# A change to a kernel

A Trainium2 kernel in raw Bass. Each change is traced through the code before it is run; then its result is given, and at the end why.

## The inputs

From the reference program:

~~~python
kernel_name = 'mk_cond_seq_d2_seqx_r4_d7c5d6'
~~~

The reference program's inputs, by name, type and shape:

~~~text
x: float32 [64, 64, 512]
itok_B_17_1546: int32 [64]
itok_B_1_2: int32 [64]
_lenS: int32 [64]
L0_cond_Wq: float32 [512, 512]
L0_cond_Wk: float32 [512, 512]
L0_cond_Wv: float32 [512, 512]
L0_cond_Wp: float32 [512, 512]
L0_cond_bp: float32 [512]
L0_cond_cW1: float32 [512, 2048]
L0_cond_cb1: float32 [2048]
L0_cond_cW2: float32 [2048, 512]
L0_cond_cb2: float32 [512]
L0_cond_mW1: float32 [1024, 2048]
L0_cond_mb1: float32 [2048]
L0_cond_mW2: float32 [2048, 512]
L0_cond_mb2: float32 [512]
L1_cond_W_down: float32 [3, 512, 256]
L1_cond_b_down: float32 [3, 256]
L1_cond_W_up: float32 [3, 256, 512]
L1_cond_b_up: float32 [3, 512]
L1_cond_gamma: float32 [3, 512]
L1_cond_beta: float32 [3, 512]
~~~

## The kernel

This version passes the check below. Parts that the changes do not touch are left out, as marked.

~~~python
from contextlib import ExitStack
import concourse.bass as bass
from concourse import mybir
P = 128
F32 = mybir.dt.float32
F32R = mybir.dt.float32r
I32 = mybir.dt.int32
ALU = mybir.AluOpType
ACT = mybir.ActivationFunctionType
AX_X = mybir.AxisListType.X
B, S, D = 64, 64, 512
H = 4 * D
# ... lines 13 to 16 left out
DC = D // P
JH = H // P
NP = TOK // P
# ... lines 20 to 45 left out
def program(nc, xT, xk, w1c, w1m, w2c, w2m, wqT, wkT, wvT, wp, bias, target, role,
# ... lines 47 to 51 left out
    with ctx:
# ... lines 53 to 77 left out
        pe_ = sb("p_exp", [P, P])
# ... lines 79 to 96 left out
            before = sb("before", [B, B], on=sorting)
# ... lines 98 to 200 left out
        s_mm, s_sum, mx_s, nmx_s, exp_s = sem("scores_mm"), sem("scores_summed"), sem("row_max"), sem("neg_max"), sem("exp_done")
        rinv_s, pn_s = sem("row_inverse"), sem("p_normalised")
# ... lines 203 to 473 left out
        def _(act):
# ... lines 475 to 494 left out
                    act.wait_ge(wa_out, DC if i < DC else 2 * DC)
                    src = wr[:, i, :] if i < DC else h1_tile[:, OB[i - DC], :]
                else:
                    k = i % 6
                    act.wait_ge(wa_in[k], 16 * (2 * s - 1 + i // 6 if k < 2 else s))
                    src = wr[:, k, :]
                ring_hi(ring_a(s, i), src, slice(0, D))
            def split_q(Q, k):
                cols = width(Q // NQ)
                if k in (0, 4, 5):
                    act.wait_ge(raw_in, raw_done(Q))
                else:
                    act.wait_ge(sums_s, 4 * Q + {1: 2, 2: 1, 3: 3, 6: 4}[k])
                ring_hi(ring_q(Q, k), wr[:, FORM[k], cols], cols)
            def split_next(Q, k):
                s, r = divmod(Q, 2 * NQ)
                if r < 2 * NQ - 1:
                    split_q(Q + 1, k)
                elif s + 1 < NS:
                    split_a(s + 1, k)
            def split_w2(Q, j):
                act.wait_ge(w2_loaded[j], 16 * (Q + 1))
                if Q and j == 0:
                    act.wait_ge(t2_half, Q)
                elif Q:
                    act.wait_ge(t2_mm, 4 * Q)
                nc.scalar.copy(w2_hi[:, j, :], w2_st[:, j, :]).then_inc(w2_hi_s, 1)
            def copy_p1(Q):
                act.wait_ge(prod[P1], Q + 1)
                nc.scalar.copy(pc[:, Q % 2, :], GB[Q // NQ % 2][0][:]).then_inc(p1_s, 1)
            def gelu(Q, which):
                gi = 4 * Q + which
                g, q = divmod(Q, NQ)
                if q == 0 and which in (C11, C21):
                    act.wait_ge(form_lo, NF * (g + 1))
                if q == 0 and g % 2 == 0 and g:
                    act.wait_ge(*((z2_stored, 8 * g) if which in (C11, C21) else (z1_stored, 8 * g)))
                if gi >= 2:
                    act.wait_ge(hlo_s, gi - 1)
                if which == C11:
                    act.wait_ge(prod[P2], Q + 1)
                else:
                    act.wait_ge(sum_s, 5 * Q + {C22: 3, C21: 4, C12: 5}[which])
                if Q:
                    act.wait_ge(*((t1_mm, Q) if which in (C11, C21) else (t2_mm, 4 * Q)))
                bias = bcol((MB1 if g % 2 else CB1) + q + (NQ if which in (C21, C22) else 0))
                src = hidden_src(Q, which)
                nc.scalar.activation(hidden_dst(which)[0], src, ACT.Gelu, bias=bias)
                nc.scalar.activation(half_f32(gi), src, ACT.Gelu, bias=bias).then_inc(gelu_s, 1)
            def form(g, i):
                s = g // 2
                if i in DIFF:
                    act.wait_ge(diff_s, 8 * g + DIFF[i] + 1)
                elif i in (4, 8):
                    n = 2 if i == 4 else 4
                    act.wait_ge(*((part_s, 4 * (2 * NQ * s + NQ - 1) + n) if g % 2 else (f2_s, DC * s + n)))
                else:
                    act.wait_ge(c1_s, DC * s + i + 1)
                nc.scalar.copy(forms[g % 2][:, i, 0, :], place(i)).then_inc(form_hi, 1)
            def quad(Q):
                q = Q % NQ
                if q:
                    for j in range(2):
                        split_w2(Q - 1, j)
                    copy_p1(Q)
                split_q(Q, P3)
                if q:
                    gelu(Q - 1, C22)
                    gelu(Q - 1, C12)
                for k in range(3):
                    split_next(Q, k)
                gelu(Q, C11)
                split_next(Q, 3)
                gelu(Q, C21)
                split_next(Q, 4)
                split_next(Q, 5)
            def tail(Q):
                for j in range(2):
                    split_w2(Q, j)
                gelu(Q, C22)
# ... lines 575 to 580 stand in the diff
                                               accum_out=rs[r, :])
                ins.then_inc(exp_s, 1)
            def normalise_p(m):
                act.wait_ge(rinv_s, m + 1)
                nc.scalar.activation(pn[:], pe_[:], ACT.Copy, scale=rinv[:, 0:1]).then_inc(pn_s, 1)
            def split_xk(m):
                act.wait_ge(xk_loaded[m % 2], 16 * (m // 2 + 1))
                if m:
                    act.wait_ge(y_mm, 2 * m)
                nc.scalar.copy(xk_hi[:], xk_st[:, m % 2, :]).then_inc(xk_hi_s, 1)
            def split_pt(m):
                act.wait_ge(pt_mm, m + 1)
                nc.scalar.copy(pt_hl[:, 0], pt_part(s_bank(m))).then_inc(pt_hi_s, 1)
            def split_y(m, h):
                p = m % NP
                act.wait_ge(y_mm, m * 2 + h + 1)
                nc.scalar.copy(ys[m // NP % 2][:, 0, 2 * h:2 * h + 2, p * P:(p + 1) * P],
                               y_parts(v_bank(m, h))[:, :, 0]).then_inc(y_hi_s, 1)
            def query(s, i):
                act.wait_ge(proj_mm, 4 * DC * s + i + 1)
                nc.scalar.copy(ts[i // DC][:, 0, i % DC, :], Y[i % 2][:]).then_inc(t_hi_s, 1)
            def attended1(s, j):
                act.wait_ge(proj_mm, 4 * DC * s + 2 * DC + j + 1)
                if s and j == 0:
                    act.wait_ge(z1_ready, DC * s)
                    act.wait_ge(hlo_s, 8 * NQ * s)
                if s and j == 2:
                    act.wait_ge(z2_s, DC * s)
                bias = bcol(BP + OB[j])
                nc.scalar.activation(a_form[:, j, 0, :], Y[j % 2][:], ACT.Identity, bias=bias).then_inc(form_hi, 1)
                nc.scalar.activation(f1[:, OB[j], :], Y[j % 2][:], ACT.Identity, bias=bias).then_inc(f1_s, 1)
            def attended2(s, j):
                act.wait_ge(proj_mm, 4 * DC * s + 3 * DC + j + 1)
                if s and j == 0:
                    act.wait_ge(z2_ready, DC * s)
                nc.scalar.activation(f2[:, OB[j], :], Y[j][:], ACT.Identity, bias=bcol(BP + OB[j])).then_inc(f2_s, 1)
            def attention(s):
                m0, Q = 2 * NP * s, 2 * NQ * s
                for c in range(DC):
                    query(s, c)
                    if c == 1:
                        split_x(2 * s + 1)
                softmax(m0)
                normalise_p(m0)
# ... lines 625 to 650 stand in the diff
                    if p in (4, 5):
                        split_q(Q, p - 4)
                attended2(s, 0)
                split_q(Q, 2)
                attended2(s, 1)
                for i in (4, 5, 6):
                    form(2 * s, i)
                attended2(s, 2)
                split_q(Q, 3)
                split_q(Q, 4)
                form(2 * s, 7)
                attended2(s, 3)
                for i in range(8, 11):
                    form(2 * s, i)
                split_q(Q, 5)
                copy_p1(Q)
                for i in range(11, NF):
                    form(2 * s, i)
            def stage_c(s):
                for q in range(NQ):
                    quad(2 * NQ * s + q)
                Q = 2 * NQ * s + NQ
                tail(Q - 1)
                for i in range(9):
                    form(2 * s + 1, i)
                copy_p1(Q)
                for i in range(9, NF):
                    form(2 * s + 1, i)
            def stage_m(s):
                for q in range(NQ, 2 * NQ):
                    quad(2 * NQ * s + q)
                tail(2 * NQ * s + 2 * NQ - 1)
            def split_l1():
                act.wait_ge(prod[P3], 2 * NQ * NS)
                for load, w in ((0, wd_hi), (1, wu_hi)):
                    act.wait_ge(l1_loaded[load], 16)
                    for j in range(R):
                        nc.scalar.copy(w[:, j].rearrange("p k n -> p (k n)"), l1_st[:, j, :]).then_inc(l1_hi, 1)
            def split_z(n, u):
                if isinstance(n, int) and n < 2:
                    act.wait_ge(l1_lo, 2 * R)
                    act.wait_ge(bu_loaded, 16 * R)
                    act.wait_ge(sorted_s, 3)
                slot = u % 4
                act.wait_ge(zl[slot], (n - slot) * 8 + 32)
                src = zs[:, slot].rearrange("p k c s -> p c k s")
                nc.scalar.copy(z_hi[:, u % 2].rearrange("p c (k s) -> p c k s", k=2), src).then_inc(zh_s, 1)
                r = act.value_load(role_t[0:1, bass.ds(n, 1)], min_val=0, max_val=R - 1)
                for c in range(DC):
                    ins = nc.scalar.activation(zf[:, slot, c, :].rearrange("p (k s) -> p k s", k=2), src[:, c],
                                               ACT.Identity, bias=bucol[:, bass.ds(r, 1), c])
                ins.then_inc(zf_s, 1)
            split_x(0)
            for j in (1, 3):
                act.wait_ge(wa_mm, j + 1)
                nc.scalar.copy(wr[:, 0:DC, j * P:(j + 1) * P],
                               X[j][:].rearrange("p (j n) -> p j n", j=DC)).then_inc(wa_out, 1)
            for i in range(DC):
                split_a(0, i)
            for j in (1, 3):
                act.wait_ge(wa_mm, DC + j + 1)
                nc.scalar.copy(h1_tile[:, :, j * P:(j + 1) * P],
                               Y[j][:].rearrange("p (j n) -> p j n", j=DC)).then_inc(wa_out, 1)
            for i in (4, 5):
                split_a(0, i)
            act.wait_ge(zero_p, 1)
            act.wait_ge(const_in, 32)
            for s in range(NS):
                attention(s)
                if s == 0:
                    act.wait_ge(row_in, 2 * R * 16)
                    act.wait_ge(sorted_s, 3)
                    act.wait_ge(wa_stored[1], 16)
                stage_c(s)
                stage_m(s)
                if s + 1 < NS:
                    split_x(2 * s + 2)
            split_l1()
            for n in range(2):
                split_z(n, n)
# ... lines 731 to 749 left out
        def _(dve):
# ... lines 751 to 980 left out
                for j in range(2):
                    split_w2(Q, j)
                hidden_lo(Q, C22)
                hidden_lo(Q, C12)
            def row_max(m):
                dve.wait_ge(s_mm, m + 1)
                parts = s_parts(s_bank(m)).rearrange("p h n -> p n h")
                for k in range(2):
                    r = slice(k * S, (k + 1) * S)
                    ins = nc.vector.reduce_sum(s_sb[r, :], parts[r, r, :], AX_X)
                ins.then_inc(s_sum, 1)
                dve.wait_ge(s_sum, m + 1)
                nc.vector.reduce_max(mx[:], s_sb[:], AX_X).then_inc(mx_s, 1)
                dve.wait_ge(mx_s, m + 1)
                nc.vector.tensor_scalar(nmx[:], mx[:], -SCALE, None, ALU.mult).then_inc(nmx_s, 1)
            def inverse(m):
                dve.wait_ge(exp_s, m + 1)
                nc.vector.reciprocal(rinv[:], rs[:]).then_inc(rinv_s, 1)
            def split_xk(m):
                dve.wait_ge(xk_hi_s, m + 1)
                nc.vector.tensor_tensor(xk_lo[:], xk_st[:, m % 2, :], f32(xk_hi[:]),
                                        ALU.subtract).then_inc(xk_lo_s, 1)
            def split_pt(m):
                dve.wait_ge(pt_hi_s, m + 1)
                nc.vector.tensor_tensor(pt_hl[:, 1], pt_part(s_bank(m)), f32(pt_hl[:, 0]),
                                        ALU.subtract).then_inc(pt_lo_s, 1)
            def split_y(m):
                p = m % NP
                y = ys[m // NP % 2]
                for h in range(2):
                    part_ = (slice(None), slice(2 * h, 2 * h + 2), slice(p * P, (p + 1) * P))
                    dve.wait_ge(y_hi_s, m * 2 + h + 1)
                    nc.vector.tensor_tensor(y[:, 1][part_], y_parts(v_bank(m, h))[:, :, 0], f32(y[:, 0][part_]),
                                            ALU.subtract).then_inc(y_rest, 1)
                for h in range(2):
                    part_ = (slice(None), slice(2 * h, 2 * h + 2), slice(p * P, (p + 1) * P))
                    dve.wait_ge(y_rest, m * 2 + h + 1)
                    nc.vector.tensor_tensor(y[:, 1][part_], y_parts(v_bank(m, h))[:, :, 1], f32(y[:, 1][part_]),
                                            ALU.add).then_inc(y_lo_s, 1)
            def query(s, i):
                dve.wait_ge(t_hi_s, 2 * DC * s + i + 1)
                t = ts[i // DC]
                nc.vector.tensor_tensor(t[:, 1, i % DC, :], Y[i % 2][:], f32(t[:, 0, i % DC, :]),
                                        ALU.subtract).then_inc(t_lo_s, 1)
            def attended1(s, j):
                dve.wait_ge(form_hi, 2 * NF * s + j + 1)
                dve.wait_ge(f1_s, DC * s + j + 1)
                nc.vector.scalar_tensor_tensor(out=a_form[:, j, 1, :], in0=Y[j % 2][:], scalar=bcol(BP + OB[j]),
                                               in1=f32(a_form[:, j, 0, :]), op0=ALU.add,
                                               op1=ALU.subtract).then_inc(form_lo, 1)
            def rest(s, c):
                if c == 0:
                    dve.wait_ge(zr_in, 16 * (s + 1))
                    dve.wait_ge(zc_in, 16 * (s + 1))
                nc.vector.tensor_tensor(zr[:, c, :], zr[:, c, :], zc[:, c, :], ALU.add).then_inc(rest_s, 1)
            def z1_sum(s, c):
                dve.wait_ge(t1_mm, 2 * NQ * (s + 1))
                dve.wait_ge(rest_s, DC * s + c + 1)
                nc.vector.scalar_tensor_tensor(out=zr[:, c, :], in0=TB[1][c][:], scalar=bcol(MB2 + c),
                                               in1=zr[:, c, :], op0=ALU.add, op1=ALU.add).then_inc(z1_s, 1)
            def z1_clip(s, c):
                if c == 0:
                    dve.wait_ge(t2_mm, 8 * NQ * (s + 1))
                dve.wait_ge(z1_s, DC * s + c + 1)
                nc.vector.tensor_scalar(zb1[:, :, c, :], batches(zr[:, c, :]), 0.0, 1.0,
                                        ALU.max, ALU.min).then_inc(z1_ready, 1)
            def z2_sum(s, c):
                if c == 0:
                    dve.wait_ge(zc2_in, 16 * (s + 1))
                dve.wait_ge(part_s, 8 * NQ * (s + 1))
                nc.vector.tensor_tensor(f2[:, c, :], f2[:, c, :], zc[:, c, :], ALU.add).then_inc(z2_s, 1)
            def z2_clip(s, c):
                dve.wait_ge(z2_s, DC * s + c + 1)
                nc.vector.tensor_scalar(zb2[:, :, c, :], batches(f2[:, c, :]), 0.0, 1.0,
                                        ALU.max, ALU.min).then_inc(z2_ready, 1)
            def attention(s):
                m0, Q, g = 2 * NP * s, 2 * NQ * s, 2 * s
                for c in range(DC):
                    query(s, c)
                    if c:
                        split_x(2 * s + 1, c - 1)
# ... lines 1062 to 1089 stand in the diff
                    if p == 3:
# ... lines 1091 to 1101 stand in the diff
                difference(g, 6)
                form(g, 5)
                difference(g, 7)
                form(g, 6)
                split_q(Q, 3)
                split_q(Q, 4)
                form(g, 7)
                difference(g, 9)
                form(g, 8)
                difference(g, 10)
                form(g, 9)
                difference(g, 11)
                form(g, 10)
                split_q(Q, 5)
                difference(g, 12)
                form(g, 11)
                difference(g, 13)
                form(g, 12)
                form(g, 13)
            def stage_c(s):
                for q in range(NQ):
                    quad(2 * NQ * s + q)
                Q, g = 2 * NQ * s + NQ - 1, 2 * s + 1
                tail(Q)
                for i in range(DC):
                    cms1(s, i)
                for i in range(DC):
                    form(g, i)
                for i in range(DC):
                    part(Q, i)
                difference(g, 5)
                form(g, 4)
                difference(g, 6)
                form(g, 5)
                difference(g, 7)
                form(g, 6)
                difference(g, 9)
                form(g, 7)
                form(g, 8)
                difference(g, 10)
                form(g, 9)
                difference(g, 11)
                form(g, 10)
                difference(g, 12)
                form(g, 11)
                difference(g, 13)
                form(g, 12)
                form(g, 13)
            def stage_m(s):
                for q in range(NQ, 2 * NQ):
                    quad(2 * NQ * s + q)
                tail(2 * NQ * s + 2 * NQ - 1)
            def split_l1(load):
                w_hi, w_lo = ((wd_hi, wd_lo), (wu_hi, wu_lo))[load]
                for r in range(R):
                    dve.wait_ge(l1_hi, R * load + r + 1)
                    nc.vector.tensor_tensor(w_lo[:, r].rearrange("p k n -> p (k n)"), l1_st[:, r, :],
                                            f32(w_hi[:, r]).rearrange("p k n -> p (k n)"),
                                            ALU.subtract).then_inc(l1_lo, 1)
            def split_z(n, u):
                dve.wait_ge(zh_s, n + 1)
                pair = (slice(None), u % 2)
                nc.vector.tensor_tensor(z_lo[pair].rearrange("p c (k s) -> p c k s", k=2),
                                        zs[:, u % 4].rearrange("p k c s -> p c k s"),
                                        f32(z_hi[pair]).rearrange("p c (k s) -> p c k s", k=2),
                                        ALU.subtract).then_inc(zl_s, 1)
            sort_groups()
            for j in (0, 2):
                dve.wait_ge(wa_mm, j + 1)
                nc.vector.tensor_copy(wr[:, 0:DC, j * P:(j + 1) * P],
                                      X[j][:].rearrange("p (j n) -> p j n", j=DC)).then_inc(wa_out, 1)
            for c in range(DC):
                split_x(0, c)
            for i in range(DC):
                split_a(0, i)
            sort_halves()
            sort_slots()
            for j in (0, 2):
                dve.wait_ge(wa_mm, DC + j + 1)
                nc.vector.tensor_copy(h1_tile[:, :, j * P:(j + 1) * P],
# ... lines 1182 to 1252 left out
            for c in range(DC):
                z2_sum(s, c)
            unit(2, 2, True, True, False)
            for c in range(DC):
                z2_clip(s, c)
# ... lines 1258 to 1273 left out
        def _(pe):
# ... lines 1275 to 1312 left out
            def query(s, i, ks=range(DC)):
                if ks[0] == 0:
                    if s == 0 and i < 2:
                        pe.wait_ge(wa_out, 2 * DC)
                    elif i < 2:
                        pe.wait_ge(part_s, 8 * NQ * s - 3 + i)
                    else:
                        pe.wait_ge(t_lo_s, 2 * DC * s + i - 1)
                    pe.wait_ge(x_lo_s, 2 * DC * s + DC * (i // DC + 1))
                project(Y[i % 2], ring_a(s, i % DC), xs[i // DC], ks)
            def attended1(s, j, ks=range(DC)):
                if ks[0] == 0:
                    if j < 2:
                        pe.wait_ge(t_lo_s, 2 * DC * s + 2 * DC - 1 + j)
                    else:
                        pe.wait_ge(form_lo, 2 * NF * s + j - 1)
                        pe.wait_ge(f1_s, DC * s + j - 1)
                m = 2 * NP * s + NP
                project(Y[j % 2], ring_a(s, DC + j), y1, ks, lambda k: pe.wait_ge(y_lo_s, 2 * m - (k < 2)))
# ... lines 1332 to 1355 left out
            def turn_p(m):
                pe.wait_ge(pn_s, m + 1)
# ... lines 1358 to 1370 left out
            def attention(s):
                m0 = 2 * NP * s
                for c in range(DC):
                    query(s, c)
                scores(m0)
                query(s, DC)
                scores(m0 + 1)
                for p in range(NP):
                    m = m0 + p
                    turn_p(m)
                    for c, k in query2_step(p):
                        query(s, DC + c, (k,))
# ... lines 1383 to 1387 left out
                for p in range(NP, 2 * NP):
                    m, j = m0 + p, p - NP
                    if p == NP:
                        attended1(s, j)
                    turn_p(m)
                    if NP < p < 2 * NP - 1:
                        attended1(s, j)
                    if p + 2 < 2 * NP:
                        scores(m + 2)
                    if p == 2 * NP - 1:
                        attended1(s, j, (0, 1))
                    values(m)
                attended1(s, DC - 1, (2, 3))
# ... lines 1401 to 1621 left out
~~~

## The check

Each version is built for the chip and then run in the instruction-level simulator with its race detector on. The run must end, and the outputs must be finite and agree with the reference within bounds. A version can fail by a data race, a semaphore race, a deadlock, NaN or inf, wrong values, a read of memory that it has not written, or a refusal by the build. The simulator fills memory that was never written with NaN and refuses most reads of bytes that still belong to an earlier tile.

## Change 1, to the kernel above

~~~diff
--- before.py
+++ after.py
@@ -575,6 +575,8 @@
                 gelu(Q, C12)
             def softmax(m):
                 act.wait_ge(nmx_s, m + 1)
+                if m:
+                    act.wait_ge(pn_s, m)
                 for k in range(2):
                     r = slice(k * S, (k + 1) * S)
                     ins = nc.scalar.activation(pe_[r, r], s_sb[r, :], ACT.Exp, bias=nmx[r, :], scale=SCALE,
@@ -625,26 +627,26 @@
                 query(s, DC)
                 for p in range(2 * NP):
                     m = m0 + p
+                    split_xk(m)
                     if p == NP:
-                        attended1(s, 0)
-                    split_xk(m)
+                        softmax(m + 1)
                     split_pt(m)
+                    if p + 1 < 2 * NP and p not in (NP - 1, NP):
+                        softmax(m + 1)
                     if p and p != NP:
                         for h in range(2):
                             split_y(m - 1, h)
-                    if p == NP - 1:
+                    if p + 1 < 2 * NP and p != NP - 1:
+                        normalise_p(m + 1)
+                    if 0 < p < NP:
                         query(s, DC + p)
+                    if p in (NP - 1, 2 * NP - 1):
                         for h in range(2):
                             split_y(m, h)
-                    if p + 1 < 2 * NP:
+                    if p == NP - 1:
                         softmax(m + 1)
                         normalise_p(m + 1)
-                    if 0 < p < NP - 1:
-                        query(s, DC + p)
-                    if p > NP:
-                        if p == 2 * NP - 1:
-                            for h in range(2):
-                                split_y(m, h)
+                    if p >= NP:
                         attended1(s, p - NP)
                     if p in (0, 2):
                         split_a(s, 6 + p // 2)
@@ -1062,28 +1064,32 @@
                     if s:
                         z1_clip(s - 1, c)
                 split_x(2 * s + 1, DC - 1)
+                if s:
+                    z2_sum(s - 1, 0)
+                    z2_sum(s - 1, 1)
                 row_max(m0)
                 inverse(m0)
                 query(s, DC)
                 for p in range(2 * NP):
                     m = m0 + p
+                    if p + 1 < 2 * NP and p != NP - 1:
+                        row_max(m + 1)
+                    split_xk(m)
                     if p == NP:
-                        attended1(s, 0)
-                    split_xk(m)
+                        inverse(m + 1)
                     split_pt(m)
+                    if p + 1 < 2 * NP and p not in (NP - 1, NP):
+                        inverse(m + 1)
                     if p and p != NP:
                         split_y(m - 1)
+                    if 0 < p < NP:
+                        query(s, DC + p)
+                    if p in (NP - 1, 2 * NP - 1):
+                        split_y(m)
                     if p == NP - 1:
-                        query(s, DC + p)
-                        split_y(m)
-                    if p + 1 < 2 * NP:
                         row_max(m + 1)
                         inverse(m + 1)
-                    if 0 < p < NP - 1:
-                        query(s, DC + p)
-                    if p > NP:
-                        if p == 2 * NP - 1:
-                            split_y(m)
+                    if p >= NP:
                         attended1(s, p - NP)
                     if p in (0, 2):
                         split_a(s, 6 + p // 2)
@@ -1091,11 +1097,10 @@
                         weight_sums(Q)
                     if p in (4, 5):
                         split_q(Q, p - 4)
-                    if s and p in (1, 2):
-                        z2_sum(s - 1, 2 * p - 2)
-                        z2_sum(s - 1, 2 * p - 1)
-                    if s and p in (3, 4, 5, 6):
-                        z2_clip(s - 1, p - 3)
+                    if s and p < 2:
+                        z2_sum(s - 1, 2 + p)
+                    if s and p in (1, 2, 4, 5):
+                        z2_clip(s - 1, (1, 2, 4, 5).index(p))
                 split_q(Q, 2)
                 difference(g, 5)
                 form(g, 4)
~~~

### Trace

1. The diff in order.
   - ACT `softmax(m)`: adds `act.wait_ge(pn_s, m)` for m > 0. Touches `pe_`, `rs`, `pn_s`.
   - ACT `attention`: `softmax(m+1)` moves ahead of `split_y(m-1)` and, at p == NP, ahead of `split_pt`. `normalise_p(m+1)` moves ahead of the query. `attended1(s, 0)` moves from the head of p == NP to its end.
   - DVE `attention`: `row_max(m+1)` moves to the head of the iteration (except p = NP-1), and `inverse(m+1)` goes next to `split_pt`. `attended1(0)` moves to the end of p == NP.
   - DVE: `z2_sum(s-1, 0)` and `(s-1, 1)` move before `row_max(m0)`; sums 2 and 3 are at p = 0, 1. `z2_clip` is at p = 1, 2, 4, 5. Touches `f2`, `zc`, `zb2`, `z2_s`, `z2_ready`.
   - PE is unchanged.

2. Size of the loops. `query(s, DC + p)` for p below NP ends at 2·DC-1 and `attended1(s, p - NP)` ends at DC-1, with DC = 4. So NP = 4 and p runs 0 to 7.

3. Does each item still run once, in index order? Queries DC+1..DC+3 run at p = 1, 2, 3 on both engines. `split_y`: p=1 gives 0, p=2 gives 1, p=3 gives 2 and 3, p=5 gives 4, p=6 gives 5, p=7 gives 6 and 7. Softmax: p=0 gives 1, p=1 gives 2, p=2 gives 3, p=3 gives 4 (late block), p=4 gives 5 (before `split_pt`), p=5 and 6 give 6 and 7. `attended1` 0..3 run at p = 4..7. `z2_sum`: 0, 1, then 2, 3. `z2_clip`: p=1→0, 2→1, 4→2, 5→3. Every constant used as a count keeps its meaning.

4. Can `softmax(m+1)` overwrite `pe_` while `normalise_p(m)` reads it? Both are on ACT. The new wait `pn_s >= m`, called with m+1, asks for m+1 increments, which is the completion of `normalise_p(m)`. That call is earlier on ACT in every iteration, so the wait can be met. Closed.

5. `rs`: `softmax(m+1)` writes it through `accum_out`, and DVE `inverse(m)` reads it. `inverse(m)` raises `rinv_s`, `normalise_p(m)` waits for it, and `pn_s` follows. `rinv`: `inverse(m+1)` waits `exp_s >= m+2`, raised by a softmax that waited for `normalise_p(m)`, the last reader. Ordered both ways.

6. `s_sb`, `mx`, `nmx`: DVE now writes them in `row_max(m+1)` at the head of p. The last readers of `s_sb` and `nmx` are the Exp instructions of `softmax(m)`; `mx` is read only by DVE's own `tensor_scalar` that writes `nmx`, which `softmax(m)` waits for. `inverse(m)` waits `exp_s >= m+1` and stands earlier on DVE: before the loop for m0, in iteration p-1 for p ≥ 1, in the late block of p=3 for m0+4, and inside p=4 for m0+5 ahead of `row_max(m0+6)`. Closed by `dve.wait_ge(exp_s, m + 1)`.

7. `pn`: `normalise_p(m+1)` writes it and PE `turn_p(m)` reads it. `split_pt(m)` on ACT waits `pt_mm >= m+1` and precedes `normalise_p(m+1)` at every p, including p = 3 and p = 4. Closed.

8. Deadlock: does `row_max(m+1)` at the head need something produced later in the same DVE iteration? At p=0 it needs `scores(m0+1)`, which PE issues before the loop, after `query(s, DC)`. That query needs `t_lo_s >= 8s+3` and `x_lo_s >= 8s+8`, both from DVE lines before the loop. At p=5, `scores(m0+6)` comes from PE's p=4, after `turn_p(m0+4)`, and any bank reuse there needs the transposed-P split of m0+3, done on DVE in p=3. At p=6, `scores(m0+7)` is likewise from PE's p=5, behind `attended1(s, 1)`, whose waits include `t_lo_s` 8s+8 and `y_lo_s`. All are earlier on DVE.

9. For p = 1, 2 and 4 the PE lines issuing scores m0+2 to m0+5 are left out. `scores(m0+1)` stands before the loop and the later loop runs two ahead, and m0+5 must be issued before the p=4 body since that body issues m0+6. In the old order `row_max(m+1)` also preceded `query(s, DC+p)`, so that dependence does not change for p = 1, 2. At p=3 the late placement is kept, after query 7 and `split_y`.

10. Iteration p=4 across engines. ACT: `split_xk(4)` (needs values 3), `softmax(5)` (needs `row_max(5)`, first on DVE), `split_pt(4)`, `normalise_p(5)`, `attended1(0)`. DVE: `row_max(5)`, `split_xk(4)`, `inverse(5)`, `split_pt(4)`, `attended1(0)`. `inverse(5)` before DVE `split_pt` needs the Exp that ACT issues before its own `split_pt`. No cycle.

11. Does the late `attended1(0)` starve PE? PE `attended1(2)` at p=6 waits `form_lo >= 2·NF·s+1` and `f1_s`, delivered at the end of p=4. `attended1(3)` at p=7 needs the one from p=5. PE `attended1(1)` uses `Y[1]`, while `Y[0]` is held for the late readers until those waits. At p=5 the ACT/DVE `attended1(1)` needs PE behind `turn_p(5)`, whose `pn` comes from ACT p=4. Satisfied.

12. PSUM bank conflict: DVE `row_max(m+1)` may now run beside ACT `split_pt(m)` and PE `turn_p(m)`. The Trainium skill says two engines on one bank and quadrant collide, reads included. The banks are `s_bank(m+1)` and `s_bank(m)`. Their definition is left out, but scores for m and m+1 are both outstanding before `turn_p(m)`, which indicates separate banks for neighbours.

13. V banks: ACT `split_y(m-1)` still precedes `normalise_p(m+1)`, hence `turn_p(m+1)`. DVE `split_y(m-1)` still precedes the next iteration's `split_pt`. Any order that `values` draws from these chains is kept.

14. `z2_sum` earlier: it waits `zc2_in` and `part_s >= 8·NQ·s`. No `part` call stands in `attention`, so the parts are earlier DVE work. Is the `zc` load free of anything DVE does after this point? The loading queue is left out; the older reader `rest` and `z1_sum` come earlier. `z2_clip(c)` waits `z2_s`, with all sums it needs before it. ACT waits `z2_s >= DC*s` at `attended1` j = 2 (p=6) and `z2_ready` in `attended2`, both met. For `zb2` written two iterations sooner, hidden-state reads are finished by the full `part_s` count, and the `z2_stored` wait in `gelu` guards the reverse direction.

15. Weighing. No operand, shape or allocation changes, and every moved access keeps an ordering chain. The riskiest new access is the Exp write of `pe_` and `rs` ahead of the old order, closed by `act.wait_ge(pn_s, m)`. The residue is the unseen bank map and the unseen load of `zc`. The forecast is that the version passes.

Verdict before the run: it passes the check (chance of passing: 83 in 100).

### Result

The version passed the check. It also gave the right result on a Trainium2 chip.

## Why change 1 passed

A near version failed with a data race:

~~~text
RaceCondition: Single-core race (core 0)
WRITE(p_exp) without proper synchronization with prior op READ(p_exp) which is Activation instruction #75, but this WRITE is only synchronized with Activation instructions through #74.
Prior Instruction I-2100 : ACT Activation wait:S[row_inverse]>=5 out=[dt.float32@p_norm_set:[[128, 128], [1, 128]]] in=[dt.float32@p_exp_set:[[128, 128], [1, 128]], 0, dt.float32@rinv_set:[[1, 128], [1, 1]], 0] func=ActivationFunctionType.Copy  update:S[p_normalised]++1
[cut]
~~~

From that version to this one:

~~~diff
--- before.py
+++ after.py
@@ -576,4 +576,6 @@
             def softmax(m):
                 act.wait_ge(nmx_s, m + 1)
+                if m:
+                    act.wait_ge(pn_s, m)
                 for k in range(2):
                     r = slice(k * S, (k + 1) * S)
@@ -1062,6 +1064,8 @@
                     if s:
                         z1_clip(s - 1, c)
-                        z2_sum(s - 1, c)
                 split_x(2 * s + 1, DC - 1)
+                if s:
+                    z2_sum(s - 1, 0)
+                    z2_sum(s - 1, 1)
                 row_max(m0)
                 inverse(m0)
@@ -1094,4 +1098,6 @@
                     if p in (4, 5):
                         split_q(Q, p - 4)
+                    if s and p < 2:
+                        z2_sum(s - 1, 2 + p)
                     if s and p in (1, 2, 4, 5):
                         z2_clip(s - 1, (1, 2, 4, 5).index(p))
~~~

The delicate place is p == NP. There ACT issues `softmax(m + 1)` before `split_pt(m)`, while at every other p it comes after. In the starting kernel `split_pt(m)` always stood first: it waits `pt_mm >= m + 1`, PE's `turn_p(m)` waits `pn_s >= m + 1`, and `pn_s` is raised by `normalise_p(m)`, the last reader of `pe_`. So Exp could not overwrite `pe_` early.

With the call moved, that chain comes too late. ACT runs `normalise_p(4)` at the end of p = 3, then `split_xk(4)`, then `softmax(5)`. `nmx_s >= 6` comes from `row_max(5)`, which does not depend on that read. The message fits: the unordered read of `p_exp` waits `S[row_inverse]>=5`, hence `normalise_p(4)`. The writer is not printed; it is likely the Exp of `softmax(5)`. `act.wait_ge(pn_s, m)`, called with 5, asks for five increments and so for that completion.

The rule, from the message, is that issue order on ACT does not by itself order a write after an earlier read for this checker. The Trainium skill calls ACT's queue strict FIFO and reports stale same-engine read-after-write; it does not settle this write-after-read on a chip. The near version on a chip: not run.

The trace in hindsight. The forecast was right. Step 4 decided it with the `pn_s` wait, though it did not say that only p == NP loses the `split_pt(m)` chain.

Step 1 is false: "`normalise_p(m+1)` moves ahead of the query". At p = 1, 2 it already stood ahead, and at p = 3 it still follows. Step 14 is false twice. "the older reader `rest` and `z1_sum`": `z1_sum` reads `TB[1]` and `zr`, not `zc`. "written two iterations sooner" holds for clips 0 and 1 only; clips 2 and 3 move from p = 5, 6 to p = 4, 5.

Steps 8, 9, 12 and 14 leaned on left-out score placement, bank map or `zc` load. The pass shows no fault there in the simulator, and the chip result was right.

To carry over. When a producer call is moved ahead of a cross-engine wait on the same engine, check whether that wait also protected a reused buffer from being overwritten before its last read, and find the semaphore raised by that last reader.
